# Three-layer graph network over 50000 nodes with edge aggregation and row normalization

A Trainium2 kernel in raw Bass, and a series of changes to it. Each change is traced through the code, then its result is given.

The kernel runs three message-passing layers and then a final stage with a linear map, a convolution and row normalization. Node rows are handled in 98 groups of 512, taken as 49 pairs, and the 12500 edges in 98 tiles of 128, taken as 14 chunks of seven. The sync and gpsimd queues move rows between DRAM and SBUF, the tensor engine multiplies and transposes into PSUM, and the scalar and vector engines copy, scale and normalize. Most working buffers come in pairs indexed by `k`, and in the final node stage `group_steps` gives the tensor, vector and scalar engines each a software pipeline in which a stage with a given lead works on group step + lead. Beyond each queue's program order, order between instructions, on one engine or across engines, comes from semaphores that the code increments and waits for by count.

## The inputs

The reference program's inputs, by name, type and shape:

~~~text
x: float32 [50000, 128]
src: int32 [12500]
dst: int32 [12500]
edge_attr_128: float32 [12500, 128]
L0_gnn_eps: float32 [3]
L0_gnn_W1: float32 [3, 128, 256]
L0_gnn_b1: float32 [3, 256]
L0_gnn_gamma: float32 [3, 256]
L0_gnn_beta: float32 [3, 256]
L0_gnn_W2: float32 [3, 256, 128]
L0_gnn_b2: float32 [3, 128]
L0_gnn_lin_w: float32 [512, 128]
L0_gnn_lin_b: float32 [128]
L1_gnn_W: float32 [128, 128]
~~~

## The kernel

This version passes the check below. Parts that the changes do not touch are left out, as marked.

~~~python
from contextlib import ExitStack
import concourse.bass as bass
from concourse import mybir
F32 = mybir.dt.float32
I32 = mybir.dt.int32
BF16 = mybir.dt.bfloat16
ALU = mybir.AluOpType
ACT = mybir.ActivationFunctionType
P = 128
D = 128
NODES = 50000
EDGES = 12500
LAYERS = 3
R = 4
GROUP = P * R
GROUPS = -(-NODES // GROUP)
PAIRS = GROUPS // 2
ROWS = GROUPS * GROUP
TAIL_P = (NODES - (GROUPS - 1) * GROUP) // R
TILES = -(-EDGES // P)
TAIL_E = EDGES - (TILES - 1) * P
CT = 7
CPAIRS = TILES // CT // 2
FAR = 1 << 20
INV_N = 1.0 / NODES
EPS = 1e-5
HALVES = ((0, 4), (4, 7))
BATCH_DMAS = 6
XS = GROUPS // (2 * CPAIRS)
X_LAG = 4
BN_STEPS = 14
def steps(eng, end):
    yield 0
    with eng.Fori(1, end) as i:
        yield i
def group_steps(eng, stages):
    def step(i, k):
        for do, lead in stages:
            t = k + lead
            if not isinstance(i, int) or 0 <= 2 * i + t < GROUPS:
                do(i + t // 2, t % 2)
    head, tail = 3, PAIRS - 1
    step(-1, 1)
    for s in range(2 * head):
        step(s // 2, s % 2)
    with eng.Fori(head, tail) as i:
        step(i, 0)
        step(i, 1)
    for s in range(2 * tail, 2 * tail + 6):
        step(s // 2, s % 2)
def gnn_kernel(nc, x, src, dst, edge_attr, eps, W1, b1, gamma, beta, W2, b2, lin_w, lin_b, Wc, out):
    ds = bass.ds
    H = [None] + [nc.dram_tensor(f"h{l}_rows", [GROUPS, P, R * D], F32).ap() for l in range(1, LAYERS + 1)]
    Z = nc.dram_tensor("z_rows", [GROUPS, P, R * D], F32).ap()
    HD = nc.dram_tensor("h_at_dst", [2 * CPAIRS, P, CT * D], F32).ap()
    GR = nc.dram_tensor("g_rows", [GROUPS, P, R * D], F32).ap()
    LAST = nc.dram_tensor("last_rows_dram", [1, TILES, D], F32).ap()
    H_flat = [x] + [h.rearrange("g p (r d) -> (g p r) d", r=R) for h in H[1:]]
    Z_flat = Z.rearrange("g p (r d) -> (g p r) d", r=R)
    GR_flat = GR.rearrange("g p (r d) -> (g p r) d", r=R)
    BODY = (GROUPS - 1) * GROUP
    x_groups = x[0:BODY, :].rearrange("(g p r) d -> g p r d", p=P, r=R)
    x_tail = x[BODY:NODES, :].rearrange("(p r) d -> p r d", r=R)
    out_groups = out[0:BODY, :].rearrange("(g p r) d -> g p (r d)", p=P, r=R)
    out_tail = out[BODY:NODES, :].rearrange("(p r) d -> p (r d)", r=R)
    ea_tiles = edge_attr[0:(TILES - 1) * P, :].rearrange("(t p) d -> p t d", p=P)
    with ExitStack() as ctx:
        def sb(name, shape, dt=F32):
            return ctx.enter_context(nc.sbuf_tensor(name, shape, dt))
        def sem(name):
            return ctx.enter_context(nc.semaphore(name))
        def sems(name, n=2):
            return [sem(f"{name}{k}") for k in range(n)]
        def bufs(name, shape, dt=F32):
            return [sb(f"{name}{k}", shape, dt) for k in range(2)]
        ident = sb("ident", [P, P])
        eq_all = sb("eq_all", [P, TILES * P], BF16)
# ... lines 78 to 116 left out
        A = sb("A", [P, TILES, D])
# ... lines 118 to 138 left out
        fT = [A[:, 32 + 16 * k:48 + 16 * k, :] for k in range(2)]
        fstat = [sb(f"fstat{k}", [P, 2, R, 6]) for k in range(2)]
        fmv = [sb(f"fmv{k}", [P, 2, R, 2]) for k in range(2)]
        fstd = [sb(f"fstd{k}", [P, 2, R]) for k in range(2)]
        fnm = [sb(f"fnm{k}", [P, 2, R]) for k in range(2)]
        fy = hsum
        fx2 = [t[:, 0:R, :] for t in msg]
        fx2T = z
        fg = hp
        fs = [t[:, 0:R * D].rearrange("p (r d) -> p r d", d=D) for t in sel]
        fo = [t[:, 0:R, :] for t in ea]
        psZ = ctx.enter_context(nc.psum_tensor("psZ", [P, 512], F32))
        psU = ctx.enter_context(nc.psum_tensor("psU", [P, 4, 512], F32))
        psH = [ctx.enter_context(nc.psum_tensor(f"psH{k}", [P, 512], F32)) for k in range(2)]
        psG = ctx.enter_context(nc.psum_tensor("psG", [P, 512], F32))
        ids_in = sem("ids_in"); ids_pad = sem("ids_pad"); consts = sem("consts"); passed = sem("passed"); ident_up = sem("ident_up")
        const_in = sem("const_in"); bc_in = sem("bc_in"); w_up = sem("w_up")
        ids_done = sem("ids_done"); ids_T = sem("ids_T"); sel_done = sem("sel_done")
        tables = sem("tables"); wcT_up = sem("wcT_up"); dve_step = sem("dve_step"); bc_pad = sem("bc_pad")
        x_in = sems("x_in", XS); x_used = sem("x_used"); x_scaled = sem("x_scaled"); z_built = sems("z_built", XS); x_add = sem("x_add")
        weights_in = sem("weights_in"); staged_src = sem("staged_src"); staged_dst = sem("staged_dst"); staged_put = sem("staged_put")
        dst_ix = sem("dst_ix"); src_ix = sem("src_ix"); hd_stored = sems("hd_stored"); hd_in = sems("hd_in"); hd_scaled = sem("hd_scaled"); pair_end_up = sem("pair_end_up")
        z_rows = sem("z_rows"); put_copied = sem("put_copied"); z_stored = sems("z_stored"); z_new_up = sems("z_new_up"); mixed = sem("mixed")
        src_in = sems("src_in"); ea_in = sems("ea_in"); ea_tail_in = sem("ea_tail_in")
        msg_up = sems("msg_up"); sel_up = sems("sel_up"); tile_sum = sems("tile_sum"); a_up = sems("a_up")
        last_in = sem("last_in"); last_out = sem("last_out"); carry_sum = sems("carry_sum"); dst_in = sems("dst_in")
        tot_up = sems("tot_up"); put_done = sems("put_done"); mix_up = sems("mix_up"); cross_sum = sems("cross_sum")
        cross_add = sem("cross_add"); got_used = sems("got_used")
        cross_T = sem("cross_T"); zz_up = sem("zz_up"); zzw = sem("zzw"); zw_up = sem("zw_up"); bn_sums = sem("bn_sums")
        bn_var_up = sem("bn_var_up"); bn_std_up = sem("bn_std_up"); bn_up = sem("bn_up")
        rows_in = sems("rows_in"); z_T = sems("z_T"); zT_up = sems("zT_up")
        u_up = sems("u_up"); v_up = sems("v_up"); h_sum = sems("h_sum"); h_bias = sems("h_bias"); h_up = sems("h_up")
        gram_up = sems("gram_up"); gram_add = sem("gram_add"); stored = sems("stored")
        f_in = sems("f_in"); f_T = sems("f_T"); f_copied = sems("f_copied"); f_lin = sems("f_lin"); f_y = sems("f_y")
        f_stat = sem("f_stat"); f_rec = sem("f_rec"); f_var = sem("f_var"); f_std = sem("f_std"); f_norm = sem("f_norm"); f_norm2 = sem("f_norm2"); f_std2 = sem("f_std2"); f_rec2 = sem("f_rec2"); f_stat2 = sem("f_stat2"); f_var2 = sem("f_var2"); f_x2 = sems("f_x2")
        f_x2T = sems("f_x2T"); f_x2c = sems("f_x2c"); f_w = sems("f_w"); f_g = sems("f_g"); f_s = sems("f_s"); f_o = sems("f_o")
        f_stored = sems("f_stored"); e_out = sem("e_out"); e_stat = sem("e_stat"); e_var = sem("e_var"); e_std = sem("e_std"); e_rec = sem("e_rec"); e_nm = sem("e_nm"); bn_step = sem("bn_step"); out_done = sems("out_done")
        def plain(eng):
            eng.sem_inc(passed, 1)
        block = ctx.enter_context(nc.Block())
        @block.sync
        def _(sp):
# ... lines 181 to 186 left out
            sp.dma_start(id_rows[TILES - 1:TILES, 1, 0:TAIL_E - 1], dst[whole + 1:EDGES].rearrange("(t p) -> t p", t=1)).then_inc(ids_in, 16)
            sp.wait_ge(bc_pad, 1)
            flat = A[:, :, :].rearrange("p t d -> p (t d)").bitcast(I32)
            sp.dma_start(flat[:, 0:EDGES], dst.partition_broadcast(P)).then_inc(bc_in, 16)
# ... lines 191 to 194 left out
            def store_x(c, q):
                sp.wait_ge(x_scaled, c * XS + q + 1)
                sp.dma_start(Z[ds(c * XS + q, 1), :, :].rearrange("o p (r d) -> (o p) r d", r=R), xg[q][:, :, 0:D]).then_inc(z_built[q], 16)
            def pass_x(c, first=False, tail=False):
                for q in range(XS):
                    if q >= X_LAG:
                        store_x(c, q - X_LAG)
                    elif not first:
                        store_x(c - 1, q - X_LAG + XS)
                    if not first:
                        sp.wait_ge(x_used, (c - 1) * XS + q + 1)
                        plain(sp)
                    sp.wait_ge(z_built[q], 16 * c)
                    plain(sp)
                    if tail and q == XS - 1:
                        sp.dma_start(xg[q][0:TAIL_P, :, 0:D], x_tail).then_inc(x_in[q], 16)
                    else:
                        sp.dma_start(xg[q][:, :, 0:D], x_groups[ds(c * XS + q, 1), :, :, :].rearrange("o p r d -> (o p) r d")).then_inc(x_in[q], 16)
            def load_hd(l, j, k):
                sp.wait_ge(hd_stored[k], 16 * (l * CPAIRS + j + 1))
                plain(sp)
                sp.wait_ge(mix_up[k], 2 * (l * CPAIRS + j))
                sp.wait_ge(msg_up[k], min(l + 1, LAYERS) * CPAIRS)
                sp.dma_start(ea[k][:, :, :], HD[ds(2 * j + k, 1), :, :].rearrange("o p (t d) -> (o p) t d", d=D)).then_inc(hd_in[k], 16)
            def load_ea(l, j, k, last=False):
                sp.wait_ge(msg_up[k], l * CPAIRS + j)
                sp.wait_ge(mix_up[k], 2 * l * CPAIRS)
                c = (2 * j + k) * CT
                if last:
                    sp.dma_start(ea[k][:, 0:CT - 1, :], ea_tiles[:, c:c + CT - 1, :]).then_inc(ea_in[k], 16)
                    sp.dma_start(ea[k][0:TAIL_E, CT - 1, :], edge_attr[(TILES - 1) * P:EDGES, :]).then_inc(ea_tail_in, 16)
                else:
                    sp.dma_start(ea[k][:, :, :], ea_tiles[:, ds(c, CT), :]).then_inc(ea_in[k], 16)
            def load_last_rows(l):
                for k in range(2):
                    sp.wait_ge(a_up[k], 2 * CPAIRS * (l + 1))
                sp.dma_start(LAST, A[P - 1:P, :, :]).then_inc(last_out, 16)
                sp.wait_ge(last_out, 16 * (l + 1))
                sp.dma_start(last_rows[:, :], LAST.rearrange("o t d -> (o t) d")).then_inc(last_in, 16)
            def h_group(y, g, to, done, tail=False):
                if y:
                    sp.dma_start(to, H[y][ds(g, 1), :, :].rearrange("o p (r d) -> (o p) r d", r=R)).then_inc(done, 16)
                elif tail:
                    sp.dma_start(to[0:TAIL_P], x_tail).then_inc(done, 16)
                else:
                    sp.dma_start(to, x_groups[ds(g, 1), :, :, :].rearrange("o p r d -> (o p) r d")).then_inc(done, 16)
            def load_rows(l, n, i):
                for k in range(2):
                    need = sp.value_load(put_need[0:1, k, ds(i, 1)], min_val=16 * CT, max_val=16 * CT * CPAIRS)
                    sp.wait_ge(put_done[k], need + 16 * CT * CPAIRS * l)
                    plain(sp)
                for k in range(2):
                    sp.wait_ge(z_T[k], n)
                    plain(sp)
                    sp.dma_start(z[k][:, :], Z[ds(2 * i + k, 1), :, :].rearrange("o p n -> (o p) n")).then_inc(rows_in[k], 16)
# ... lines 250 to 304 left out
            def load_f(i, k, last=False):
                if not isinstance(i, int) or i:
                    for half in range(2):
                        sp.wait_ge(f_T[half], 4 * i + 2 * k - 2)
                for y in range(LAYERS + 1):
                    h_group(y, 2 * i + k, fh[k][y], f_in[k], last and k == 1)
            def store_f(i, k, tail=False):
                sp.wait_ge(f_g[k], i + 1)
                sp.dma_start(GR[ds(2 * i + k, 1), :, :].rearrange("o p (r d) -> (o p) r d", r=R), fg[k][:, :, :]).then_inc(f_stored[k], 16)
                sp.wait_ge(f_s[k], i + 1)
                sp.dma_start(Z[ds(2 * i + k, 1), :, :].rearrange("o p (r d) -> (o p) r d", r=R), fs[k]).then_inc(f_stored[k], 16)
                sp.wait_ge(f_o[k], i + 1)
                if tail:
                    sp.dma_start(out_tail.rearrange("p (r d) -> p r d", r=R), fo[k][0:TAIL_P]).then_inc(f_stored[k], 16)
                else:
                    sp.dma_start(out_groups[ds(2 * i + k, 1), :, :].rearrange("o p (r d) -> (o p) r d", r=R), fo[k]).then_inc(f_stored[k], 16)
            for i in range(3):
                for k in range(2):
# ... lines 323 to 337 left out
            for k in range(2):
                sp.wait_ge(f_stored[k], 48 * PAIRS)
            for j in steps(sp, CPAIRS):
                for k in range(2):
# ... lines 342 to 345 left out
        def _(pool):
            taken = [0]
            def after(ins):
                taken[0] += 1
                ins.then_inc(consts, 1)
                pool.wait_ge(consts, taken[0])
# ... lines 352 to 354 left out
            flat = A[:, :, :].rearrange("p t d -> p (t d)").bitcast(I32)
            pool.memset(flat[:, EDGES:TILES * P], FAR).then_inc(bc_pad, 1)
            pool.iota(pair_end[:, :], pattern=[[2 * GROUP, PAIRS]], base=2 * GROUP, channel_multiplier=0).then_inc(pair_end_up, 1)
            after(pool.memset(ident[:, :], 0.0))
# ... lines 359 to 373 left out
            def stage(table, ix, c, done, n):
                pool.tensor_copy(ix[:, :], table[:, ds(c * CT, CT)]).then_inc(done, 1)
                pool.wait_ge(done, n)
                plain(pool)
            def gather(rows, to, ix, done):
                for t in range(CT):
                    pool.indirect_dma_start(to[:, t, :], None, rows, bass.IndirectOffsetOnAxis(ix[:, t:t + 1], 0),
                                            bounds_check=rows.shape[0] - 1, oob_is_err=False).then_inc(done, 16)
            def scatter(rows, ix, target, done):
                for t in range(CT):
                    pool.indirect_dma_start(target, bass.IndirectOffsetOnAxis(ix[:, t:t + 1], 0), rows[:, t, :], None,
                                            bounds_check=NODES - 1, oob_is_err=False).then_inc(done, 16)
            def gather_src(l, j, k, rows):
                if l < LAYERS:
                    pool.wait_ge(hd_stored[k], 16 * CPAIRS * (l + 1))
                    pool.wait_ge(got_used[k], l * CPAIRS + j)
                else:
                    pool.wait_ge(tile_sum[k], l * CPAIRS + j)
                c = 2 * j + k
                stage(src_i, get_ix[k], c, staged_src, l * 2 * CPAIRS + c + 1)
                gather(rows, got[k], get_ix[k], src_in[k])
            def gather_dst(l, j, k, rows):
                c = 2 * j + k
                if l:
                    need = pool.value_load(reach[0:1, ds(c, 1)], min_val=16, max_val=16 * PAIRS)
                    for kk in range(2):
                        if l < LAYERS:
                            pool.wait_ge(z_stored[kk], need + 16 * PAIRS * (l - 1))
                        else:
                            pool.wait_ge(f_stored[kk], need * 3)
                    pool.wait_ge(got_used[k], l * CPAIRS)
                pool.wait_ge(hd_stored[k], 16 * (l * CPAIRS + j))
# ... lines 406 to 408 left out
            def store_hd(l, j, k):
                pool.wait_ge(dst_in[k], 16 * CT * (l * CPAIRS + j + 1))
                plain(pool)
                pool.dma_start(HD[ds(2 * j + k, 1), :, :].rearrange("o p (t d) -> (o p) t d", d=D), got[k][:, :, :]).then_inc(hd_stored[k], 16)
            def gather_all_dst(l, rows):
                gather_dst(l, 0, 0, rows)
                gather_dst(l, 0, 1, rows)
                store_hd(l, 0, 0)
                with pool.Fori(1, CPAIRS) as j:
                    gather_dst(l, j, 0, rows)
                    store_hd(l, j - 1, 1)
                    gather_dst(l, j, 1, rows)
                    store_hd(l, j, 0)
            def gather_all_src(l, rows):
                gather_src(l, 0, 0, rows)
                store_hd(l, CPAIRS - 1, 1)
                gather_src(l, 0, 1, rows)
                with pool.Fori(1, CPAIRS) as j:
                    gather_src(l, j, 0, rows)
                    gather_src(l, j, 1, rows)
# ... lines 429 to 455 left out
            for k in range(2):
                pool.wait_ge(f_stored[k], 48 * PAIRS)
            gather_all_src(LAYERS, GR_flat)
            for j in steps(pool, CPAIRS):
                for k in range(2):
# ... lines 461 to 463 left out
                    stage(put_i, put_ix[k], c, staged_put, LAYERS * 2 * CPAIRS + c + 1)
                    pool.wait_ge(e_out, c + 1)
                    plain(pool)
                    scatter(msg[k], put_ix[k], out, out_done[k])
        @block.vector
        def _(dve):
            taken = [0]
            def after(ins):
                ins.then_inc(dve_step, 1)
                taken[0] += 1
                dve.wait_ge(dve_step, taken[0])
            dve.wait_ge(ids_in, 96)
            for slot, row in ((0, 0), (2, 3)):
# ... lines 477 to 508 left out
            dve.tensor_tensor(lin[:, 0, :], lin[:, 0, :], ident[:, :], ALU.add)
            dve.wait_ge(wcT_up, 1)
            dve.tensor_copy(wcT[:, :], psG[:, 0:D]).then_inc(tables, 1)
            def add_gram(n):
                dve.wait_ge(gram_up[1], n + 1)
                dve.wait_ge(gram_add, n)
                dve.tensor_tensor(gram[:, :], gram[:, :], psG[:, 0:D + 1], ALU.add).then_inc(gram_add, 1)
            dve.wait_ge(ident_up, 1)
            def scale_x(c):
                for q in range(XS):
                    dve.wait_ge(x_in[q], 16 * (c + 1))
                    dve.tensor_scalar(xg[q][:, :, 0:D], xg[q][:, :, 0:D], self_w[:, 0:1], None, ALU.mult).then_inc(x_scaled, 1)
                dve.wait_ge(x_used, (c + 1) * XS)
                dve.wait_ge(x_add, c)
                dve.tensor_tensor(gram[:, :], gram[:, :], psG[:, 0:D + 1], ALU.add).then_inc(x_add, 1)
# ... lines 524 to 533 left out
            def make_total(l, j, k):
                dve.wait_ge(carry_sum[k], l * CPAIRS + j + 1)
                for b, (lo, hi) in enumerate(HALVES):
                    ins = dve.tensor_tensor(tot[k][:, lo:hi, :], A[:, ds((2 * j + k) * CT + lo, hi - lo), :],
                                            psU[:, 2 * k + b, 0:(hi - lo) * D].rearrange("p (t d) -> p t d", d=D), ALU.add)
                return ins
            def make_mix(l, j, k):
                n = l * CPAIRS + j
                c = 2 * j + k
                dve.wait_ge(hd_in[k], 16 * (n + 1))
                if l == 0:
                    dve.tensor_scalar(ea[k][:, :, :], ea[k][:, :, :], self_w[:, 0:1], None, ALU.mult).then_inc(hd_scaled, 1)
                    dve.wait_ge(hd_scaled, c + 1)
                dve.wait_ge(tot_up[k], n + 1)
                dve.scalar_tensor_tensor(mix[k][:, :, 0:D], tot[k][:, :, :], 0.5, ea[k][:, :, :], ALU.mult, ALU.add).then_inc(mixed, 1)
                dve.tensor_tensor(A[:, ds(c * CT, CT), :], tot[k][:, :, :], ea[k][:, :, :], ALU.add).then_inc(z_rows, 1)
                dve.wait_ge(z_rows, l * 2 * CPAIRS + c + 1)
                dve.wait_ge(mixed, l * 2 * CPAIRS + c + 1)
                rep = rep_c[:, ds(c * CT, CT)]
                dve.tensor_tensor(mix[k][:, :, 0:D], mix[k][:, :, 0:D], rep.unsqueeze(2).to_broadcast([P, CT, D]), ALU.mult).then_inc(mix_up[k], 1)
                dve.tensor_copy(mix[k][:, :, D:D + 1], rep.unsqueeze(2)).then_inc(mix_up[k], 1)
            def add_cross(l, j, k):
                n = l * CPAIRS + j
                dve.wait_ge(cross_sum[k], n + 1)
                dve.wait_ge(cross_add, 2 * n + k)
                dve.tensor_tensor(cross[:, :], cross[:, :], psH[k][:, 0:D + 1], ALU.add).then_inc(cross_add, 1)
            def finish_pair(l, n):
                for k in range(2):
                    dve.wait_ge(h_sum[k], n + 1)
                    dve.wait_ge(h_up[k], n)
                    dve.tensor_tensor(hsum[k][:, :, :], psH[k][:, :].rearrange("p (r d) -> p r d", d=D),
                                      b2_bc[:, :, :].to_broadcast([P, R, D]), ALU.add).then_inc(h_bias[k], 1)
                    if l < LAYERS - 1:
                        dve.wait_ge(h_bias[k], n + 1)
                        dve.wait_ge(gram_up[k], n)
                        dve.wait_ge(z_stored[k], 16 * n)
                        dve.tensor_scalar(z_new[k][:, :, 0:D], hsum[k][:, :, :], 0.0, self_w[:, l + 1:l + 2], ALU.max, ALU.mult).then_inc(z_new_up[k], 1)
            dve.wait_ge(w_up, 16)
            after(dve.tensor_scalar(self_w[:, :], eps_in[:, :], 1.0, None, ALU.add))
            def mask_sel(c):
                part = sel_all[:, ds(c * 2 * CT * P, 2 * CT * P)].rearrange("j (t e) -> j t e", e=P)
                mask = later[:, ds(c * 2 * CT, 2 * CT)]
                dve.tensor_tensor(part, part, mask.unsqueeze(2).to_broadcast([TILES, 2 * CT, P]), ALU.mult).then_inc(sel_done, 1)
            for c in steps(dve, CPAIRS):
                mask_sel(c)
                scale_x(c)
            for l in range(LAYERS):
                done = [0]
                def step(ins):
                    ins.then_inc(bn_step, 1)
                    done[0] += 1
                    dve.wait_ge(bn_step, l * BN_STEPS + done[0])
                dve.wait_ge(weights_in, 16 * BATCH_DMAS * (l + 1))
                for j in steps(dve, CPAIRS - 1):
                    make_msg(l, j, 0)
                    if l == 0:
# ... lines 590 to 594 left out
                make_msg(l, CPAIRS - 1, 1, last=True)
                for j in steps(dve, CPAIRS):
                    for k in range(2):
                        make_total(l, j, k).then_inc(tot_up[k], 1)
# ... lines 599 to 607 left out
                step(dve.tensor_tensor(zz[:, :], zz[:, :], psZ[:, 0:D], ALU.add))
                step(dve.tensor_scalar(zmean[:, :], zmean[:, :], INV_N, None, ALU.mult))
                step(dve.memset(gram[:, :], 0.0))
                step(dve.memset(cross[:, :], 0.0))
                dve.tensor_scalar(zz[:, :], zz[:, :], INV_N, None, ALU.mult).then_inc(zz_up, 1)
                dve.wait_ge(zzw, l + 1)
                dve.tensor_tensor(zw[:, :], w1[:, :], psZ[:, 0:2 * D], ALU.mult).then_inc(zw_up, 1)
                dve.wait_ge(bn_sums, l + 1)
                step(dve.tensor_copy(bn_mu[:, :], psG[:, 2:4]))
                step(dve.tensor_tensor(bn_sq[:, :], bn_mu[:, :], bn_mu[:, :], ALU.mult))
                step(dve.tensor_tensor(bn_var[:, :], psG[:, 0:2], bn_sq[:, :], ALU.subtract))
                dve.tensor_scalar(bn_var[:, :], bn_var[:, :], 0.0, EPS, ALU.max, ALU.add).then_inc(bn_var_up, 1)
                dve.wait_ge(bn_std_up, l + 1)
                step(dve.reciprocal(bn_scale[:, :], bn_std[:, :]))
                step(dve.tensor_tensor(bn_scale[:, :], bn_scale[:, :], bn_in[:, 1, :], ALU.mult))
                step(dve.tensor_tensor(bn_mu[:, :], bn_mu[:, :], bn_in[:, 0, :], ALU.add))
                step(dve.tensor_tensor(bn_mu[:, :], bn_in[:, 0, :], bn_mu[:, :], ALU.subtract))
                step(dve.tensor_tensor(bn_mu[:, :], bn_mu[:, :], bn_scale[:, :], ALU.mult))
                dve.tensor_tensor(bn_bias[:, :], bn_mu[:, :], bn_in[:, 2, :], ALU.add).then_inc(bn_up, 1)
                assert done[0] == BN_STEPS
                for i in steps(dve, PAIRS):
                    finish_pair(l, l * PAIRS + i)
                    if l < LAYERS - 1:
                        add_gram(l * PAIRS + i)
            def rows_stat(i, k, half):
                dve.wait_ge((f_y[k], f_s[k])[half], i + 1)
                for r in range(R):
                    last = dve.bn_stats(fstat[k][:, half, r, :], (fy, fs)[half][k][:, r, :])
                last.then_inc((f_stat, f_stat2)[half], 1)
            def rows_aggregate(i, k, half):
                dve.wait_ge((f_stat, f_stat2)[half], 2 * i + k + 1)
                dve.wait_ge((f_x2[k], f_o[k])[half], i)
                plain(dve)
                for r in range(R):
                    last = dve.bn_aggr(fmv[k][:, half, r, :], fstat[k][:, half, r, :])
                last.then_inc((f_var, f_var2)[half], 1)
            def rows_rstd(i, k, half):
                dve.wait_ge((f_std, f_std2)[half], 2 * i + k + 1)
                dve.reciprocal(fstd[k][:, half, :], fstd[k][:, half, :]).then_inc((f_rec, f_rec2)[half], 1)
            def rows_shift(i, k, half):
                dve.wait_ge((f_rec, f_rec2)[half], 2 * i + k + 1)
                dve.scalar_tensor_tensor(fnm[k][:, half, :], fmv[k][:, half, :, 0], -1.0, fstd[k][:, half, :],
                                         ALU.mult, ALU.mult).then_inc((f_norm, f_norm2)[half], 1)
            def normalize(i, k, half):
                dve.wait_ge((f_norm, f_norm2)[half], 2 * i + k + 1)
                src_t, dst_t, up = ((fy[k], fx2[k], f_x2[k]), (fs[k], fo[k], f_o[k]))[half]
                if half == 0:
                    dve.wait_ge(f_s[k], i)
                    dve.wait_ge(f_x2T[k], i)
                else:
                    dve.wait_ge(f_stored[k], 48 * i)
                for r in range(R):
                    last = dve.tensor_scalar(dst_t[:, r, :], src_t[:, r, :], fstd[k][:, half, r:r + 1], fnm[k][:, half, r:r + 1],
                                             ALU.mult, ALU.add)
                last.then_inc(up, 1)
            def add_bias(i, k):
                dve.wait_ge(f_lin[k], i + 1)
                dve.wait_ge(f_x2[k], i)
                dve.tensor_tensor(fy[k][:, :, :], psU[:, k, :].rearrange("p (r d) -> p r d", d=D),
                                  linb_bc[:, :, :].to_broadcast([P, R, D]), ALU.add).then_inc(f_y[k], 1)
            def add_conv(i, k):
                dve.wait_ge(f_w[k], i + 1)
                dve.wait_ge(f_stored[k], 48 * i)
                dve.tensor_tensor(fs[k], psH[k][:, :].rearrange("p (r d) -> p r d", d=D), fx2[k], ALU.add).then_inc(f_s[k], 1)
            def of(do, half):
                return lambda i, k: do(i, k, half)
            group_steps(dve, ((of(rows_rstd, 0), -1), (add_conv, -3), (of(rows_shift, 0), -1), (of(rows_rstd, 1), -4),
                              (of(rows_stat, 1), -3), (of(normalize, 0), -1), (of(rows_shift, 1), -4), (of(rows_aggregate, 1), -3),
                              (add_bias, 0), (of(normalize, 1), -4), (of(rows_stat, 0), 0), (of(rows_aggregate, 0), 0)))
            def edge_stats(j, k):
                n = 2 * j + k
                if not (isinstance(j, int) and j == 0):
                    dve.wait_ge(e_out, n - 1)
                dve.wait_ge(carry_sum[k], LAYERS * CPAIRS + j + 1)
                for b, (lo, hi) in enumerate(HALVES):
                    last = dve.tensor_tensor(mix[k][:, lo:hi, 0:D], A[:, ds(n * CT + lo, hi - lo), :],
                                             psU[:, 2 * k + b, 0:(hi - lo) * D].rearrange("p (t d) -> p t d", d=D), ALU.add)
                last.then_inc(tot_up[k], 1)
                dve.wait_ge(tot_up[k], LAYERS * CPAIRS + j + 1)
                dve.wait_ge(hd_in[k], 16 * (LAYERS * CPAIRS + j + 1))
                dve.tensor_tensor(mix[k][:, :, 0:D], mix[k][:, :, 0:D], ea[k][:, :, :], ALU.add).then_inc(mix_up[k], 2)
                dve.wait_ge(mix_up[k], 2 * (LAYERS * CPAIRS + j + 1))
                for t in range(CT):
                    last = dve.bn_stats(estat[k][:, t, :], mix[k][:, t, 0:D])
                last.then_inc(e_stat, 1)
                dve.wait_ge(e_stat, n + 1)
                plain(dve)
                for t in range(CT):
                    last = dve.bn_aggr(emv[k][:, t, :], estat[k][:, t, :])
                last.then_inc(e_var, 1)
            def edge_norm(j, k):
                n = 2 * j + k
                dve.wait_ge(e_std, n + 1)
                dve.reciprocal(estd[k][:, :], estd[k][:, :]).then_inc(e_rec, 1)
                dve.wait_ge(e_rec, n + 1)
                dve.scalar_tensor_tensor(enm[k][:, :], emv[k][:, :, 0], -1.0, estd[k][:, :], ALU.mult, ALU.mult).then_inc(e_nm, 1)
                dve.wait_ge(e_nm, n + 1)
                dve.wait_ge(out_done[k], 16 * CT * j)
                for t in range(CT):
                    last = dve.tensor_scalar(msg[k][:, t, :], mix[k][:, t, 0:D], estd[k][:, t:t + 1], enm[k][:, t:t + 1], ALU.mult, ALU.add)
                last.then_inc(e_out, 1)
            edge_stats(0, 0)
            for j in steps(dve, CPAIRS - 1):
                edge_stats(j, 1)
                edge_norm(j, 0)
# ... lines 713 to 718 left out
        def _(pe):
# ... lines 720 to 723 left out
            pe.wait_ge(const_in, 48)
            pe.transpose(psG[:, 0:P], wc_in[:, :], ident[:, :]).then_inc(wcT_up, 1)
            pe.wait_ge(tables, 1)
            def gram_pair(n, tail):
                pe.wait_ge(gram_add, n)
                for k in range(2):
                    pe.wait_ge(z_new_up[k], n + 1)
                    parts = TAIL_P if tail and k == 1 else P
                    for r in range(R):
                        last = pe.matmul(psG[:, 0:D + 1], z_new[k][0:parts, r, 0:D], z_new[k][0:parts, r, 0:D + 1],
                                         start=k == 0 and r == 0, stop=k == 1 and r == R - 1)
                    last.then_inc(gram_up[k], 1)
            def x_gram_sums(c, tail=False):
                pe.wait_ge(x_add, c)
                for q in range(XS):
                    pe.wait_ge(x_scaled, c * XS + q + 1)
                    parts = TAIL_P if tail and q == XS - 1 else P
                    for r in range(R):
                        last = pe.matmul(psG[:, 0:D + 1], xg[q][0:parts, r, 0:D], xg[q][0:parts, r, 0:D + 1],
                                         start=q == 0 and r == 0, stop=q == XS - 1 and r == R - 1)
                    last.then_inc(x_used, 1)
            def tile_sums(l, j, k, final=False):
# ... lines 746 to 757 left out
            def carry_sums(l, j, k):
                pe.wait_ge(sel_up[k], l * 2 * CPAIRS + CPAIRS + j + 1)
                for t in range(CT):
                    last = pe.matmul(psU[:, 2 * k + t // 4, (t % 4) * D:(t % 4 + 1) * D], sel[k][0:TILES, t * P:(t + 1) * P],
                                     last_rows[:, :], start=True, stop=True)
                last.then_inc(carry_sum[k], 1)
            def cross_sums(l, j, k):
                n = l * CPAIRS + j
                pe.wait_ge(mix_up[k], 2 * (n + 1))
                pe.wait_ge(cross_add, 2 * n)
                for t in range(CT):
                    last = pe.matmul(psH[k][:, 0:D + 1], tot[k][:, t, :], mix[k][:, t, 0:D + 1], start=t == 0, stop=t == CT - 1)
                last.then_inc(cross_sum[k], 1)
            def transposes(n, k):
                pe.wait_ge(rows_in[k], 16 * (n + 1))
                pe.wait_ge(zT_up[1 - k], n + k)
                for r in range(R):
                    last = pe.transpose(psZ[:, r * P:(r + 1) * P], z[k][:, r * D:(r + 1) * D], ident[:, :])
                last.then_inc(z_T[k], 1)
            def up(n, k):
                pe.wait_ge(zT_up[k], n + 1)
                for c in range(2):
                    pe.wait_ge(v_up[k], 2 * n + c if c == 0 else 2 * n)
                    pe.matmul(psU[:, 2 * k + c, :], w1[:, c * D:(c + 1) * D], zT[k][:, :], start=True, stop=True).then_inc(u_up[k], 1)
            def down(n, k):
                pe.wait_ge(v_up[k], 2 * n + 2)
                pe.wait_ge(h_bias[k], n)
                for r in range(R):
                    for c in range(2):
                        last = pe.matmul(psH[k][:, r * D:(r + 1) * D], vT[k][:, c, r * P:(r + 1) * P], w2[:, c, :],
                                         start=c == 0, stop=c == 1)
                last.then_inc(h_sum[k], 1)
# ... lines 790 to 844 left out
            def transpose_h(i, k):
                pe.wait_ge(f_in[k], 64 * (i + 1))
                for y in range(LAYERS + 1):
                    bank = (psZ, psG)[y % 2]
                    pe.wait_ge(f_copied[y % 2], 4 * i + 2 * k + y // 2)
                    for r in range(R):
                        last = pe.transpose(bank[:, r * P:(r + 1) * P], fh[k][y][:, r, :], ident[:, :])
                    last.then_inc(f_T[y % 2], 1)
            def linear(i, k):
                for half in range(2):
                    pe.wait_ge(f_copied[half], 4 * i + 2 * k + 2)
                pe.wait_ge(f_y[k], i)
                for r in range(R):
                    for y in range(LAYERS + 1):
# ... lines 859 to 861 left out
            def transpose_x2(i, k):
                pe.wait_ge(f_x2[k], i + 1)
                pe.wait_ge(f_x2c[k], i)
                for r in range(R):
                    last = pe.transpose(psU[:, 2 + k, r * P:(r + 1) * P], fx2[k][:, r, :], ident[:, :])
                last.then_inc(f_x2T[k], 1)
            def convolve(i, k):
                pe.wait_ge(f_x2c[k], i + 1)
                pe.wait_ge(f_s[k], i)
                pe.wait_ge(f_g[k], i)
                for r in range(R):
                    last = pe.matmul(psH[k][:, r * D:(r + 1) * D], fx2T[k][:, r * P:(r + 1) * P], wcT[:, :], start=True, stop=True)
                last.then_inc(f_w[k], 1)
            group_steps(pe, ((transpose_h, 1), (transpose_x2, -2), (linear, 0), (convolve, -2)))
            for j in steps(pe, CPAIRS):
                for k in range(2):
                    tile_sums(LAYERS, j, k, final=True)
            pe.wait_ge(last_in, 16 * (LAYERS + 1))
            for k in range(2):
                pe.wait_ge(a_up[k], 2 * CPAIRS * (LAYERS + 1))
            for j in steps(pe, CPAIRS):
                for k in range(2):
                    pe.wait_ge(tot_up[k], LAYERS * CPAIRS + j)
                    carry_sums(LAYERS, j, k)
        @block.scalar
        def _(act):
# ... lines 888 to 896 left out
            def carry_chunk(l, j, k):
                act.wait_ge(sel_done, CPAIRS)
                act.wait_ge(tile_sum[k], (l + 1) * CPAIRS)
                act.wait_ge(carry_sum[k], l * CPAIRS + j)
                act.copy(sel[k][0:TILES, :], sel_all[:, ds((2 * j + k) * CT * P, CT * P)]).then_inc(sel_up[k], 1)
            def copy_z(n, k):
                act.wait_ge(z_T[k], n + 1)
                act.wait_ge(u_up[k], 2 * n)
                act.copy(zT[k][:, :], psZ[:, :]).then_inc(zT_up[k], 1)
            def relu_u(n, k):
                for c in range(2):
                    act.wait_ge(u_up[k], 2 * n + c + 1)
                    act.wait_ge(h_sum[k], n)
                    act.activation(vT[k][:, c, :], psU[:, 2 * k + c, :], ACT.Relu, bias=bn_bias[:, c:c + 1],
                                   scale=bn_scale[:, c:c + 1]).then_inc(v_up[k], 1)
            def relu_h(l, n, k):
                act.wait_ge(h_bias[k], n + 1)
                act.wait_ge(stored[k], 16 * n)
                act.activation(hp[k][:, :, :], hsum[k][:, :, :], ACT.Relu).then_inc(h_up[k], 1)
            act.wait_ge(tables, 1)
            for l in range(LAYERS):
                if l:
                    act.wait_ge(put_copied, 2 * CPAIRS * l)
                for j in steps(act, CPAIRS):
                    for k in range(2):
                        edge_chunk(l, j, k)
                for j in steps(act, CPAIRS):
                    for k in range(2):
                        carry_chunk(l, j, k)
# ... lines 926 to 930 left out
                act.wait_ge(bn_up, l + 1)
                for i in steps(act, PAIRS - 1):
                    m = l * PAIRS + i
                    for k in range(2):
                        relu_u(m, k)
                        copy_z(m + 1, k)
                    for k in range(2):
                        relu_h(l, m, k)
                for k in range(2):
                    relu_u(l * PAIRS + PAIRS - 1, k)
                for k in range(2):
                    relu_h(l, l * PAIRS + PAIRS - 1, k)
            def root(i, k, half):
                act.wait_ge((f_var, f_var2)[half], 2 * i + k + 1)
                act.activation(fstd[k][:, half, :], fmv[k][:, half, :, 1], ACT.Sqrt, bias=eps_c[:, :]).then_inc((f_std, f_std2)[half], 1)
            def copy_h(i, k):
                act.wait_ge(f_lin[k], i)
                for y in range(LAYERS + 1):
                    act.wait_ge(f_T[y % 2], 4 * i + 2 * k + y // 2 + 1)
                    act.copy(fT[k][:, 4 * y:4 * y + 4, :], (psZ, psG)[y % 2][:, :].rearrange("p (r d) -> p r d", d=D)).then_inc(f_copied[y % 2], 1)
            def copy_x2(i, k):
                act.wait_ge(f_x2T[k], i + 1)
                act.wait_ge(f_w[k], i)
                act.copy(fx2T[k][:, :], psU[:, 2 + k, :]).then_inc(f_x2c[k], 1)
            def copy_g(i, k):
                act.wait_ge(f_w[k], i + 1)
                act.wait_ge(f_s[k], i + 1)
                act.wait_ge(f_stored[k], 48 * i)
                act.copy(fg[k][:, :, :], psH[k][:, :].rearrange("p (r d) -> p r d", d=D)).then_inc(f_g[k], 1)
            group_steps(act, ((copy_h, 1), (lambda i, k: root(i, k, 0), -1), (lambda i, k: root(i, k, 1), -4), (copy_x2, -2),
                              (copy_g, -3)))
            for k in range(2):
                act.wait_ge(f_stored[k], 48 * PAIRS)
            for j in steps(act, CPAIRS):
                for k in range(2):
                    edge_chunk(LAYERS, j, k)
            for j in steps(act, CPAIRS):
                for k in range(2):
                    carry_chunk(LAYERS, j, k)
                    act.wait_ge(e_var, 2 * j + k + 1)
                    act.activation(estd[k][:, :], emv[k][:, :, 1], ACT.Sqrt, bias=eps_c[:, :]).then_inc(e_std, 1)
_INS = ["x", "src", "dst", "edge_attr_128", "L0_gnn_eps", "L0_gnn_W1", "L0_gnn_b1", "L0_gnn_gamma", "L0_gnn_beta",
        "L0_gnn_W2", "L0_gnn_b2", "L0_gnn_lin_w", "L0_gnn_lin_b", "L1_gnn_W"]
def kernel(**inputs):
    import numpy as _np
    import concourse.bacc as _bacc
    from concourse import mybir as _mybir
    from concourse.bass_utils import run_bass_kernel_spmd as _run
    nc = _bacc.Bacc("TRN2", target_bir_lowering=False, num_devices=1)
    arrays, args = {}, []
    for name in _INS:
        a = _np.ascontiguousarray(inputs[name])
        arrays[f"in_{name}"] = a
        args.append(nc.dram_tensor(f"in_{name}", a.shape, _mybir.dt.from_np(a.dtype), kind="ExternalInput").ap())
    result = nc.dram_tensor("out_rows", (NODES, D), F32, kind="ExternalOutput").ap()
    gnn_kernel(nc, *args, result)
    r = _run(nc, [arrays], core_ids=[0])
    return r.results[0]["out_rows"]
~~~

## The check

Each version is built for the chip and then run in the instruction-level simulator with its race detector on. The run must end, and the outputs must be finite and agree with the reference within bounds. A version can fail by a data race (a PSUM bank conflict among them), a semaphore race, a deadlock, NaN or inf, wrong values, a read of memory that it has not written, or a refusal by the build. The simulator fills memory that was never written with NaN and refuses most reads of bytes that still belong to an earlier tile.

## Change 1, to the kernel above

~~~diff
--- before.py
+++ after.py
@@ -629,25 +629,24 @@
                     finish_pair(l, l * PAIRS + i)
                     if l < LAYERS - 1:
                         add_gram(l * PAIRS + i)
-            def rows_stat(i, k, half):
-                dve.wait_ge((f_y[k], f_s[k])[half], i + 1)
+            def layer_norm(i, k, half, src_t):
+                stat, var = ((f_stat, f_var), (f_stat2, f_var2))[half]
                 for r in range(R):
-                    last = dve.bn_stats(fstat[k][:, half, r, :], (fy, fs)[half][k][:, r, :])
-                last.then_inc((f_stat, f_stat2)[half], 1)
-            def rows_aggregate(i, k, half):
-                dve.wait_ge((f_stat, f_stat2)[half], 2 * i + k + 1)
+                    last = dve.bn_stats(fstat[k][:, half, r, :], src_t[:, r, :])
+                last.then_inc(stat, 1)
+                dve.wait_ge(stat, 2 * i + k + 1)
                 dve.wait_ge((f_x2[k], f_o[k])[half], i)
                 plain(dve)
                 for r in range(R):
                     last = dve.bn_aggr(fmv[k][:, half, r, :], fstat[k][:, half, r, :])
-                last.then_inc((f_var, f_var2)[half], 1)
-            def rows_rstd(i, k, half):
-                dve.wait_ge((f_std, f_std2)[half], 2 * i + k + 1)
-                dve.reciprocal(fstd[k][:, half, :], fstd[k][:, half, :]).then_inc((f_rec, f_rec2)[half], 1)
-            def rows_shift(i, k, half):
-                dve.wait_ge((f_rec, f_rec2)[half], 2 * i + k + 1)
+                last.then_inc(var, 1)
+            def finish_norm(i, k, half):
+                std, rec, norm = ((f_std, f_rec, f_norm), (f_std2, f_rec2, f_norm2))[half]
+                dve.wait_ge(std, 2 * i + k + 1)
+                dve.reciprocal(fstd[k][:, half, :], fstd[k][:, half, :]).then_inc(rec, 1)
+                dve.wait_ge(rec, 2 * i + k + 1)
                 dve.scalar_tensor_tensor(fnm[k][:, half, :], fmv[k][:, half, :, 0], -1.0, fstd[k][:, half, :],
-                                         ALU.mult, ALU.mult).then_inc((f_norm, f_norm2)[half], 1)
+                                         ALU.mult, ALU.mult).then_inc(norm, 1)
             def normalize(i, k, half):
                 dve.wait_ge((f_norm, f_norm2)[half], 2 * i + k + 1)
                 src_t, dst_t, up = ((fy[k], fx2[k], f_x2[k]), (fs[k], fo[k], f_o[k]))[half]
@@ -660,24 +659,25 @@
                     last = dve.tensor_scalar(dst_t[:, r, :], src_t[:, r, :], fstd[k][:, half, r:r + 1], fnm[k][:, half, r:r + 1],
                                              ALU.mult, ALU.add)
                 last.then_inc(up, 1)
-            def add_bias(i, k):
+            def front(i, k):
                 dve.wait_ge(f_lin[k], i + 1)
                 dve.wait_ge(f_x2[k], i)
                 dve.tensor_tensor(fy[k][:, :, :], psU[:, k, :].rearrange("p (r d) -> p r d", d=D),
                                   linb_bc[:, :, :].to_broadcast([P, R, D]), ALU.add).then_inc(f_y[k], 1)
-            def add_conv(i, k):
+                dve.wait_ge(f_y[k], i + 1)
+                layer_norm(i, k, 0, fy[k])
+            def back(i, k):
                 dve.wait_ge(f_w[k], i + 1)
                 dve.wait_ge(f_stored[k], 48 * i)
                 dve.tensor_tensor(fs[k], psH[k][:, :].rearrange("p (r d) -> p r d", d=D), fx2[k], ALU.add).then_inc(f_s[k], 1)
-            def of(do, half):
-                return lambda i, k: do(i, k, half)
-            group_steps(dve, ((of(rows_rstd, 0), -1), (add_conv, -3), (of(rows_shift, 0), -1), (of(rows_rstd, 1), -4),
-                              (of(rows_stat, 1), -3), (of(normalize, 0), -1), (of(rows_shift, 1), -4), (of(rows_aggregate, 1), -3),
-                              (add_bias, 0), (of(normalize, 1), -4), (of(rows_stat, 0), 0), (of(rows_aggregate, 0), 0)))
+                dve.wait_ge(f_s[k], i + 1)
+                layer_norm(i, k, 1, fs[k])
+            def finish(i, k, half):
+                finish_norm(i, k, half)
+                normalize(i, k, half)
+            group_steps(dve, ((back, -3), (lambda i, k: finish(i, k, 0), -1), (lambda i, k: finish(i, k, 1), -4), (front, 0)))
             def edge_stats(j, k):
                 n = 2 * j + k
-                if not (isinstance(j, int) and j == 0):
-                    dve.wait_ge(e_out, n - 1)
                 dve.wait_ge(carry_sum[k], LAYERS * CPAIRS + j + 1)
                 for b, (lo, hi) in enumerate(HALVES):
                     last = dve.tensor_tensor(mix[k][:, lo:hi, 0:D], A[:, ds(n * CT + lo, hi - lo), :],
@@ -691,6 +691,8 @@
                     last = dve.bn_stats(estat[k][:, t, :], mix[k][:, t, 0:D])
                 last.then_inc(e_stat, 1)
                 dve.wait_ge(e_stat, n + 1)
+                if not (isinstance(j, int) and j == 0):
+                    dve.wait_ge(e_out, n - 1)
                 plain(dve)
                 for t in range(CT):
                     last = dve.bn_aggr(emv[k][:, t, :], estat[k][:, t, :])
~~~

The change regroups the row-normalization functions of the vector engine into `front`, `back` and `finish`, and in `edge_stats` places the `e_out` wait just ahead of `bn_aggr`. Two things are to be checked: whether every read of `mix[k]` by `edge_norm` is ordered before `edge_stats` rewrites it, and whether the new `group_steps` order lets every wait on `f_std`, `f_std2` and `f_w` be met.

`edge_norm` ends with seven `dve.tensor_scalar` instructions that read `mix[k]`, and only the last raises `e_out`. Chunk n reuses the buffer of chunk n - 2, whose reads bring `e_out` to n - 1. The changed `edge_stats` writes `mix[k]` first and reaches `dve.wait_ge(e_out, n - 1)` only before `bn_aggr`. For n = 2 the write waits just for `carry_sum[0]` at 23. That sum needs `tot_up[0]` at 22 and scalar work behind `e_var` at 2, both raised by `edge_stats(0, 0)` and `edge_stats(0, 1)`, ahead of `edge_norm(0, 0)`. The last vector result awaited before the reads is `enm[0]`. Program order alone does not protect these reads. With the calls alternating as `edge_stats(j, 1)` and `edge_norm(j, 0)` do, no wait orders the reads of `mix[0]` before this write: a data race.

Step s of `group_steps` runs `back` for group s - 3, `finish` for s - 1 and s - 4, then `front` for s. `f_w` comes from `convolve` in tensor step s - 1; `f_std` and `f_std2` follow `front` and `back` of vector step s - 1. Those waits can be met.

Verdict: it fails with a data race.

Result: the version failed with a data race.

~~~text
RaceCondition: Single-core race (core 0)
WRITE(mix0) without proper synchronization with prior op READ(mix0) which is DVE instruction #4264, but this WRITE is only synchronized with DVE instructions through #4263.
Prior Instruction I-5449 : DVE TensorScalarPtr wait:S[out_done0]>=0 out=[dt.float32@msg0_set:[[896, 128], [1, 128]]] in=[dt.float32@mix0_set:[[910, 128], [1, 128]], dt.float32@estd0_set:[[7, 128], [1, 1]], dt.float32@enm0_set:[[7, 128], [1, 1]]] op0=AluOpType.mult reverse0=False op1=AluOpType.add reverse1=False apply_transpose=False is_tensor_scalar_addr=False is_scalar_tensor_tensor=False is_tensor_tensor_scan=False negate_second_output=False 
[cut]
~~~

## Change 2, to the kernel above

~~~diff
--- before.py
+++ after.py
@@ -629,25 +629,24 @@
                     finish_pair(l, l * PAIRS + i)
                     if l < LAYERS - 1:
                         add_gram(l * PAIRS + i)
-            def rows_stat(i, k, half):
-                dve.wait_ge((f_y[k], f_s[k])[half], i + 1)
+            def layer_norm(i, k, half, src_t):
+                stat, var = ((f_stat, f_var), (f_stat2, f_var2))[half]
                 for r in range(R):
-                    last = dve.bn_stats(fstat[k][:, half, r, :], (fy, fs)[half][k][:, r, :])
-                last.then_inc((f_stat, f_stat2)[half], 1)
-            def rows_aggregate(i, k, half):
-                dve.wait_ge((f_stat, f_stat2)[half], 2 * i + k + 1)
+                    last = dve.bn_stats(fstat[k][:, half, r, :], src_t[:, r, :])
+                last.then_inc(stat, 1)
+                dve.wait_ge(stat, 2 * i + k + 1)
                 dve.wait_ge((f_x2[k], f_o[k])[half], i)
                 plain(dve)
                 for r in range(R):
                     last = dve.bn_aggr(fmv[k][:, half, r, :], fstat[k][:, half, r, :])
-                last.then_inc((f_var, f_var2)[half], 1)
-            def rows_rstd(i, k, half):
-                dve.wait_ge((f_std, f_std2)[half], 2 * i + k + 1)
-                dve.reciprocal(fstd[k][:, half, :], fstd[k][:, half, :]).then_inc((f_rec, f_rec2)[half], 1)
-            def rows_shift(i, k, half):
-                dve.wait_ge((f_rec, f_rec2)[half], 2 * i + k + 1)
+                last.then_inc(var, 1)
+            def finish_norm(i, k, half):
+                std, rec, norm = ((f_std, f_rec, f_norm), (f_std2, f_rec2, f_norm2))[half]
+                dve.wait_ge(std, 2 * i + k + 1)
+                dve.reciprocal(fstd[k][:, half, :], fstd[k][:, half, :]).then_inc(rec, 1)
+                dve.wait_ge(rec, 2 * i + k + 1)
                 dve.scalar_tensor_tensor(fnm[k][:, half, :], fmv[k][:, half, :, 0], -1.0, fstd[k][:, half, :],
-                                         ALU.mult, ALU.mult).then_inc((f_norm, f_norm2)[half], 1)
+                                         ALU.mult, ALU.mult).then_inc(norm, 1)
             def normalize(i, k, half):
                 dve.wait_ge((f_norm, f_norm2)[half], 2 * i + k + 1)
                 src_t, dst_t, up = ((fy[k], fx2[k], f_x2[k]), (fs[k], fo[k], f_o[k]))[half]
@@ -660,20 +659,23 @@
                     last = dve.tensor_scalar(dst_t[:, r, :], src_t[:, r, :], fstd[k][:, half, r:r + 1], fnm[k][:, half, r:r + 1],
                                              ALU.mult, ALU.add)
                 last.then_inc(up, 1)
-            def add_bias(i, k):
+            def front(i, k):
                 dve.wait_ge(f_lin[k], i + 1)
                 dve.wait_ge(f_x2[k], i)
                 dve.tensor_tensor(fy[k][:, :, :], psU[:, k, :].rearrange("p (r d) -> p r d", d=D),
                                   linb_bc[:, :, :].to_broadcast([P, R, D]), ALU.add).then_inc(f_y[k], 1)
-            def add_conv(i, k):
+                dve.wait_ge(f_y[k], i + 1)
+                layer_norm(i, k, 0, fy[k])
+            def back(i, k):
                 dve.wait_ge(f_w[k], i + 1)
                 dve.wait_ge(f_stored[k], 48 * i)
                 dve.tensor_tensor(fs[k], psH[k][:, :].rearrange("p (r d) -> p r d", d=D), fx2[k], ALU.add).then_inc(f_s[k], 1)
-            def of(do, half):
-                return lambda i, k: do(i, k, half)
-            group_steps(dve, ((of(rows_rstd, 0), -1), (add_conv, -3), (of(rows_shift, 0), -1), (of(rows_rstd, 1), -4),
-                              (of(rows_stat, 1), -3), (of(normalize, 0), -1), (of(rows_shift, 1), -4), (of(rows_aggregate, 1), -3),
-                              (add_bias, 0), (of(normalize, 1), -4), (of(rows_stat, 0), 0), (of(rows_aggregate, 0), 0)))
+                dve.wait_ge(f_s[k], i + 1)
+                layer_norm(i, k, 1, fs[k])
+            def finish(i, k, half):
+                finish_norm(i, k, half)
+                normalize(i, k, half)
+            group_steps(dve, ((back, -3), (lambda i, k: finish(i, k, 0), -1), (lambda i, k: finish(i, k, 1), -4), (front, 0)))
             def edge_stats(j, k):
                 n = 2 * j + k
                 if not (isinstance(j, int) and j == 0):
~~~

The change merges the vector engine's row-normalization stages into `front`, `back` and `finish`, and passes `group_steps` four stages in place of twelve. Two things are to be checked: whether each read of `fstat`, `fstd` and `fnm` waits for the instruction that wrote them, and whether `back` has read `fx2[k]` before `normalize` for the next group of that `k` overwrites it.

`layer_norm` raises `stat` on its last `bn_stats`, and `dve.wait_ge(stat, 2 * i + k + 1)` stands before `bn_aggr`. Groups run in order with one count each, so that value belongs to this group. `bn_aggr` raises `var`; `root` waits for it, writes `fstd` and raises `std`. `finish_norm` waits for `std`, then for `rec` before writing `fnm`, and `normalize` waits for the count that `norm` raised. Each read therefore follows its writer. For reuse, `bn_aggr` waits for `f_x2[k]` or `f_o[k]` at i, so the previous group of that `k` has finished reading `fstd` and `fnm`. Its read of `fstat` ended before `root` raised the `std` already awaited.

`back` for group g runs in step g + 3, reads `fx2[k]` and raises `f_s[k]`. `finish` with half 0 for group g + 2 runs in the same step, after `back` in the tuple, and its `dve.wait_ge(f_s[k], i)` requires exactly that count. `dve.wait_ge(f_x2T[k], i)` covers the transpose's read. The `f_w` that `back` needs comes from tensor step g + 2, whose `f_x2`, `f_y` and `f_s` waits are met by vector step g + 1, so the circle stays open.

Verdict: it passes the check.

Result: the version passed the check.

## Change 3, to the kernel above

~~~diff
--- before.py
+++ after.py
@@ -948,6 +948,12 @@
                 for y in range(LAYERS + 1):
                     act.wait_ge(f_T[y % 2], 4 * i + 2 * k + y // 2 + 1)
                     act.copy(fT[k][:, 4 * y:4 * y + 4, :], (psZ, psG)[y % 2][:, :].rearrange("p (r d) -> p r d", d=D)).then_inc(f_copied[y % 2], 1)
+            def normalize_out(i, k):
+                act.wait_ge(f_norm2, 2 * i + k + 1)
+                act.wait_ge(f_stored[k], 48 * i)
+                for r in range(R):
+                    last = act.activation(fo[k][:, r, :], fs[k][:, r, :], ACT.Identity, bias=fnm[k][:, 1, r:r + 1], scale=fstd[k][:, 1, r:r + 1])
+                last.then_inc(f_o[k], 1)
             def copy_x2(i, k):
                 act.wait_ge(f_x2T[k], i + 1)
                 act.wait_ge(f_w[k], i)
@@ -958,7 +964,7 @@
                 act.wait_ge(f_stored[k], 48 * i)
                 act.copy(fg[k][:, :, :], psH[k][:, :].rearrange("p (r d) -> p r d", d=D)).then_inc(f_g[k], 1)
             group_steps(act, ((copy_h, 1), (lambda i, k: root(i, k, 0), -1), (lambda i, k: root(i, k, 1), -4), (copy_x2, -2),
-                              (copy_g, -3)))
+                              (copy_g, -3), (normalize_out, -5)))
             for k in range(2):
                 act.wait_ge(f_stored[k], 48 * PAIRS)
             for j in steps(act, CPAIRS):
~~~

The change adds a scalar-engine stage `normalize_out`, at lead -5, that writes `fo[k]` from `fs[k]` and increments `f_o[k]`, while the vector engine's `normalize` stage stays as printed. Two things are to be checked: whether accesses to `fo[k]` are ordered and each count of `f_o[k]` stands for one finished group, and whether `fs[k]`, `fstd[k]` and `fnm[k]` hold their group's values until `normalize_out` has read them.

`normalize_out` and the vector engine's `normalize` with half 1 both write `fo[k]` and both raise `f_o[k]`, so a group that reaches both yields two counts. In `store_f(1, 0)` the third DMA reads `fo[0]` after `sp.wait_ge(f_o[k], i + 1)`, a wait for 2. Group 0 alone supplies that: `normalize` in vector step 4 and `normalize_out` in scalar step 5. The earlier waits there, for `f_g[0]` and `f_s[0]` at 2, are met by `copy_g` and `add_conv` of group 2 in step 5.

`normalize` for group 2 runs in vector step 6. Its `dve.wait_ge(f_stored[k], 48 * i)` asks for 48, which covers only group 0's three DMAs. The DMA that takes `f_stored[0]` from 80 to 96 can still be reading `fo[0]` while this write lands: a data race.

`fs[0]` is a second fault. Before `normalize_out(0, 0)`, the scalar queue runs `copy_g(1, 0)`, whose `act.wait_ge(f_s[k], i + 1)` means `add_conv(1, 0)` has replaced group 0's sums, while half 1 of `fstd[0]` and `fnm[0]` is still group 0's. Those wrong values would show only in the final comparison; the race stops the run first.

Verdict: it fails with a data race.

Result: the version failed with a data race.

~~~text
RaceCondition: Single-core race (core 0)
WRITE(ea0) without proper synchronization with prior op READ(ea0) that updates f_stored0 to 96, but this WRITE only waited on f_stored0 >= 48. The prior op is SDMA packets on HWDGE queue of SP (qSPDynamicHW) engines 0,1,2,3,4,5,6,7,8,9,10,11,12,13,14,15 (#1146 on engine 0).
Prior Instruction I-1569 :  SP DMACopy wait:S[f_o0]>=R[SP_tmp_1556] out=[dt.float32@out_rows_set:R[SP_tmp_1563][[512, 128], [1, 512]], R64[SP_bcreg1_lo:SP_bcreg1_hi]] in=[dt.float32@ea0_set:[[896, 128], [1, 512]], R64[SP_bcreg1_lo:SP_bcreg1_hi]] queue=qSPDynamicHW mode=Copy oob_is_err=True cce_op=AluOpType.bypass single_packet=False ant_dge_precooked=True  update:S[f_stored0]+=16
[cut]
~~~
